# A change to a kernel

A Trainium2 kernel in raw Bass. Each change is traced through the code before it is run; then its result is given, and at the end why.

## The inputs

From the reference program:

~~~python
kernel_name = 'mk_decoder_postln_d1_seqx_r4_95dfd9'
~~~

The reference program's inputs, by name, type and shape:

~~~text
x: float32 [16, 256, 512]
ctx_2048: float32 [16, 256, 512]
L0_attn_Wq: float32 [512, 512]
L0_attn_Wk: float32 [512, 512]
L0_attn_Wv: float32 [512, 512]
L0_attn_Wo: float32 [512, 512]
L0_attn_bo: float32 [512]
L0_attn_lq1: float32 [16]
L0_attn_lq2: float32 [16]
L0_attn_lk1: float32 [16]
L0_attn_lk2: float32 [16]
L0_xattn_decay: float32 [1, 16, 1]
L0_ffn_W_fc: float32 [2048, 512]
L0_ffn_W_proj: float32 [512, 2048]
~~~

## The kernel

This version passes the check below. Parts that the changes do not touch are left out, as marked.

~~~python
import itertools
from contextlib import ExitStack
import concourse.bass as bass
from concourse import mybir
import numpy as np
F32 = mybir.dt.float32
F32R = mybir.dt.float32r
BF16 = mybir.dt.bfloat16
I32 = mybir.dt.int32
ALU = mybir.AluOpType
ACT = mybir.ActivationFunctionType
AX = mybir.AxisListType.X
P = 128
B, S, D = 16, 256, 512
T = B * S
SB = 512
NSB = T // SB
TT = SB // P
KC = D // P
H = 16
HD = D // H
QD = HD // 2
LANES = P // H
G = SB // LANES
HID = 2048
HC = HID // P
WGROUP = 64
FMAX = float(np.finfo(np.float32).max)
FEPS = float(np.finfo(np.float32).eps)
LN_EPS = 1e-5
LAM_INIT = 0.8 - 0.6 * float(np.exp(-0.3 * 12))
QSCALE = float(QD) ** -0.5
SCAN_SCALE = 2.0 ** -20
SCAN_CLAMP = 2.0 ** 59
SCAN_VAR_MAX = FMAX / D * SCAN_SCALE ** 2
RSQRT_MAGIC = 1597463007.0
def at(i, per, k):
    return i * per + k
def lane_slot(t):
    return (t % 4) * 2 + t // 4
def later(i):
    return not (isinstance(i, int) and i == 0)
# ... lines 43 to 49 stand in the diff
    wo_scr = nc.dram_tensor("wo_scr", [2, P, KC, D], F32, kind="Internal").ap()
    d_scr = nc.dram_tensor("d_scr", [P, 4, G // 4 * H], F32, kind="Internal").ap()
    w1_scr = nc.dram_tensor("w1_scr", [NSB, P, 2 * D], F32, kind="Internal").ap()
    w2_scr = nc.dram_tensor("w2_scr", [NSB, P, 2 * D], F32, kind="Internal").ap()
    with ExitStack() as stack:
# ... lines 55 to 62 stand in the diff
                spot[r] = region[r]
        def sb(r, name, shape, dt):
            size = int(np.prod(shape[1:])) * (2 if dt == BF16 else 4)
            where = spot[r]
            spot[r] += (size + 31) // 32 * 32
            return nc.alloc_sbuf_tensor_at(name, shape, dt, offset=where)
        ident = sb("s", "ident", [P, P], F32)
        ones = sb("s", "ones", [P, 1], F32)
        lvec = sb("s", "lvec", [P, 4, QD], F32)
        lprod = sb("s", "lprod", [P, 2, QD], F32)
        lsum = sb("s", "lsum", [P, 2], F32)
        lexp = sb("s", "lexp", [P, 2], F32)
        lam = sb("s", "lam", [P, 1], F32)
        row_max = sb("s", "row_max", [P, 2, G // 2], F32)
        row_sum = sb("s", "row_sum", [P, 2, G // 2], F32)
        row_inv = sb("s", "row_inv", [P, 2, G // 2], F32)
        o_ms = sb("s", "o_ms", [P, G], F32)
        o_rs = sb("s", "o_rs", [P, G], F32)
        blk = sb("s", "blk", [P, P], BF16)
        spot_s = spot["s"]
        gscale = sb("s", "gscale", [P, 2 * D], BF16)
        spot["s"] = spot_s
        late_sq = sb("s", "late_sq", [P, SB], F32)
        neg_half = sb("s", "neg_half", [P, TT], F32)
        three_halves = sb("s", "three_halves", [P, G], F32)
        pt1 = sb("s", "pt1", [P, G], F32)
        pt2 = sb("s", "pt2", [P, G], F32)
        stats = sb("s", "stats", [P, TT, 6], F32)
        o_stats = sb("s", "o_stats", [P, TT, 6], F32)
        moments = sb("s", "moments", [P, TT, 2], F32)
        ln_x = sb("s", "ln_x", [P, TT], F32)
        ln_rs = sb("s", "ln_rs", [P, TT], F32)
        h_ms = sb("s", "h_ms", [P, TT], F32)
        h_rs = sb("s", "h_rs", [P, TT], F32)
        dec = sb("s", "dec", [P, KC], F32)
        wh = sb("x", "wh", [P, 3, KC, D], F32R)
        wl = sb("x", "wl", [P, 3, KC, D], F32R)
        xth = sb("x", "xth", [P, 2, KC, SB], F32R)
        spot_x = spot["x"]
# ... lines 102 to 119 stand in the diff
        spot["c"] += G * H * 4
        wo_lo = sb("c", "wo_lo", [P, KC, D], F32R)
        spot["c"] -= KC * D * 4
        wo_raw = sb("c", "wo_raw", [P, KC, D], F32)
        wo_hi = sb("c", "wo_hi", [P, KC, D], F32R)
        restart()
        woh = sb("x", "woh", [P, KC, D], F32R)
        wol = sb("x", "wol", [P, KC, D], F32R)
        spot_x = spot["x"]
        ot = sb("x", "ot", [P, KC, SB], F32)
        spot["x"] = spot_x
        otl = sb("x", "otl", [P, KC, SB], F32R)
        oth = sb("x", "oth", [P, KC, SB], F32R)
        late = sb("x", "late", [P, 4, G // 2, 2 * H], F32)
        spot["x"] -= 4 * G * H * 4
        dbd_q = sb("x", "dbd_q", [P, LANES, G // 4, H], F32)
        spot_x = spot["x"]
        late_dt = sb("x", "late_dt", [P, G, H], F32)
        spot["x"] = spot_x
        vo = sb("x", "vo", [P, HD, G], F32)
        xb = sb("x", "xb", [P, TT, D], F32)
        x2n = sb("x", "x2n", [P, TT, D], F32)
        cx = sb("x", "cx", [P, KC, SB], F32)
        x2h = sb("x", "x2h", [P, KC, SB], F32R)
        bob = sb("x", "bob", [P, D], F32)
# ... lines 145 to 151 stand in the diff
        h_sq = sb("c", "h_sq", [P, 2, SB], F32)
        h_acc = sb("c", "h_acc", [P, SB], F32)
        x2c = sb("c", "x2c", [P, TT, D], F32)
        res = sb("c", "res", [P, TT, D], F32)
        spot["c"] -= G * H * 4
        late_neg = sb("c", "late_neg", [P, G // 2, 2 * H], F32)
        ps_f = stack.enter_context(nc.psum_tensor("ps_f", [P, 2, 512], F32))
        ps_s = stack.enter_context(nc.psum_tensor("ps_s", [P, 4, 512], F32))
        ps_o = stack.enter_context(nc.psum_tensor("ps_o", [P, 512], F32))
        ps_t = stack.enter_context(nc.psum_tensor("ps_t", [P, 512], F32))
        id_set = sem("id_set")
        const_ok = sem("const_ok")
        lam_ld, lam_step, lam_exp = sem("lam_ld"), sem("lam_step"), sem("lam_exp")
        wraw_ld = [sem(f"wraw_ld{m}") for m in range(4)]
        wtr_hi, wtr_lo, wo_wr = (sem(n) for n in ("wtr_hi", "wtr_lo", "wo_wr"))
        zeroed = sem("zeroed")
        passed = sem("passed")
        xa_ld = sem("xa_ld")
        wq_part = [sem(f"wq_part{k}") for k in range(KC - 1)]
# ... lines 171 to 177 stand in the diff
        d_wr, dbd_q_ld = sem("d_wr"), sem("dbd_q_ld")
        s_ps = sem("s_ps")
        s_neg, s_y, s_add, s_max, s_cap = (sem(n) for n in ("s_neg", "s_y", "s_add", "s_max", "s_cap"))
        s_sub, s_exp, s_sum = sem("s_sub"), sem("s_exp"), sem("s_sum")
        s_inv, s_p1, s_p2, s_diff = sem("s_inv"), sem("s_p1"), sem("s_p2"), sem("s_diff")
        av_ps = sem("av_ps")
        av_cp, av_sq = sem("av_cp"), sem("av_sq")
        o_red = sem("o_red")
        o_seed, o_root = sem("o_seed"), sem("o_root")
        n_root, m_root, m2_root = sem("n_root"), sem("m_root"), sem("m2_root")
        o_done = sem("o_done")
        o_rdy = sem("o_rdy")
        wt_ld = sem("wt_ld")
        wt_b, wt_sg = sem("wt_b"), sem("wt_sg")
        wt_ps = sem("wt_ps")
        wt_gs, wt_pn = sem("wt_gs"), sem("wt_pn")
        wt_md, wt_qs = sem("wt_md"), sem("wt_qs")
        wt_wr = sem("wt_wr")
        wo_ld, bo_ld, dec_ld = (sem(n) for n in ("wo_ld", "bo_ld", "dec_ld"))
        w1_ld = [sem(f"w1_ld{n}") for n in range(2)]
        w2_ld = [sem(f"w2_ld{n}") for n in range(2)]
        ot_ld, xb_ld, cx_ld = sem("ot_ld"), sem("xb_ld"), sem("cx_ld")
        ot_hi, ot_lo = sem("ot_hi"), sem("ot_lo")
        xb_bias = sem("xb_bias")
        cx_sq = sem("cx_sq")
        scanned = sem("scanned")
        rs_ps = sem("rs_ps")
        op_ps = sem("op_ps")
        y_done, y_st = sem("y_done"), sem("y_st")
        n_step = sem("n_step")
        x1_done = sem("x1_done")
        z_done, z_cap, z_st = sem("z_done"), sem("z_cap"), sem("z_st")
# ... lines 210 to 235 left out
        LATE = NSB - 1
        def is_late(i):
            return isinstance(i, int) and i == LATE
        def mix_bank(i, c):
            return ps_t[:] if is_late(i) else ps_o[:]
        def o_tile(i):
            return vo if is_late(i) else o_sb
        def o_squares(i):
            return late_sq if is_late(i) else o_sq
# ... lines 245 to 248 left out
        def half(r):
            return slice(r * D, (r + 1) * D)
        def proj_bank(i, t):
            return ps_o[:] if later(i) else (ps_f[:, 0, :], ps_f[:, 1, :], ps_t[:], ps_o[:])[t]
# ... lines 253 to 261 left out
                body(h * 2 + 1, 1, True, True)
            body(NSB - 2, 0, True, True)
            body(NSB - 1, 1, True, True)
        LAG = 3
        AT_CTX = [0, 1, 2, 3]
        AT_PROJ = [2, 3, 4, 5]
        AT_SCAN = [7, 8, 9, 10]
        AT_OUT = 9
        LATE_CLEAN = {1: 1, 6: 2, 9: 3}
        LATE_SHIFT = {0: 0, 4: 1, 11: 2}
        LATE_EXP = {(0, 1): 0, (0, 5): 1, (0, 13): 2, (1, 0): 3}
        LATE_SECOND = {1: (0,), 2: (1, 3)}
        LATE_MIX = {(2, 11): 0, (3, 1): 1, (3, 4): 2, (4, 1): 3}
        LATE_ORDER = (0, 2, 1, 3)
        def phase_b(eng, body):
            body(0, True, False, True)
            for i in range(1, NSB - 2):
                body(i, True, True, True)
            body(NSB - 2, True, True, False)
            body(NSB - 1, False, True, False)
        block = stack.enter_context(nc.Block())
        @block.sync
        def _(sp):
            def wo_write():
                sp.wait_ge(wtr_hi, 16)
                sp.wait_ge(wtr_lo, 16)
                for part in range(2):
                    sp.dma_start(wo_scr[part], (wo_hi, wo_lo)[part][:].bitcast(F32)).then_inc(wo_wr, 16)
            def hold(*waits):
                for n, (signal, value) in enumerate(waits):
                    if n and not isinstance(value, int):
                        sp.sem_inc(passed, 1)
# ... lines 294 to 322 stand in the diff
                for t in lanes:
                    sp.dma_start(dbd[H * t:H * (t + 1), t, :, :],
                                 dt[H * t:H * (t + 1), :, :]).then_inc(dbd_ld, 16)
            def o_write(i):
                hold((o_done, at(i, 4, 4)))
                sp.dma_start(o_scr[i].rearrange("t (a e) g -> (t a) e g", e=HD), o_tile(i)[:]).then_inc(o_wr, 16)
            def late_spill():
                sp.wait_ge(d_tr, LATE + 1)
# ... lines 331 to 337 stand in the diff
                                 v_scr[LATE, t].rearrange("(h e) g -> h e g", e=HD)).then_inc(v2_ld, 16)
            def dbd_q_load(c):
                if c == 0:
                    sp.wait_ge(zeroed, 3)
                else:
                    sp.wait_ge(av_ps, at(LATE, 16, 4 * c))
                for t in range(LANES):
                    sp.dma_start(dbd_q[H * t:H * (t + 1), t, :, :].rearrange("p g h -> p (g h)"),
                                 d_scr[H * t:H * (t + 1), c, :]).then_inc(dbd_q_ld, 16)
            def x_load(i, par):
                hold((f_ps, at(i - 1, 12, 0)) if later(i - 1) else (xa_ld, 16))
                sp.dma_start(x_raw[:, par, :, :], xt_in[i]).then_inc(xa_ld, 16)
            def cx_load(i):
                sp.dma_start(cx[:], ctx_in[i]).then_inc(cx_ld, 16)
            def w_load(i, u):
                if u:
                    hold((wt_wr, at(i, 32, 16)))
                    sp.dma_start(w_in[:].rearrange("p (r d) -> p r d", d=D), proj_in[i]).then_inc(wt_ld, 16)
                    return
                if later(i):
                    hold((wt_wr, at(i, 32, 0)))
                sp.dma_start(w_in[:].rearrange("p (k n) -> p k n", k=KC), fc_in[i]).then_inc(wt_ld, 16)
            def w_write(i, u):
                hold((wt_qs, at(i, 4, 2 * u + 2)))
                sp.dma_start((w1_scr, w2_scr)[u][i], w_in[:]).then_inc(wt_wr, 16)
            def qkvo_load(m):
                sp.dma_start(weight_raw(m), w_qkvo[m]).then_inc(wraw_ld[m], 16)
            for k in range(KC):
                sp.dma_start(w_raw[:, 0, k, :], w_qkvo[0, :, k, :]).then_inc((*wq_part, wraw_ld[0])[k], 16)
                sp.dma_start(x_raw[:, 0, k, :], xt_in[0, :, k, :]).then_inc((*x_part, xa_ld)[k], 16)
            qkvo_load(1)
            w_load(0, 0)
# ... lines 370 to 372 left out
            for n, l in enumerate((lq1, lk1, lq2, lk2)):
                sp.dma_start(lvec[:, n, :], l.rearrange("(a n) -> a n", a=1).to_broadcast([P, QD])).then_inc(lam_ld, 16)
# ... lines 375 to 378 left out
            def body(i, par, do_2, do_1):
                if isinstance(i, int) and i == NSB - 1:
                    hold((f_ps, at(i, 12, 0)))
                    cx_load(0)
                    sp.dma_start(xb[:], x_t[0]).then_inc(xb_ld, 16)
                elif later(i):
                    x_load(i + 1, 1 - par)
                if do_2:
                    dbd_load(i - 2)
                if later(i):
                    w_write(i - 1, 1)
                    w_load(i, 0)
                if do_1:
                    second_half_load(i - 1)
                if do_1:
                    v2_load(i - 1)
                w_write(i, 0)
                w_load(i, 1)
                first_half_load(i)
                if not later(i):
                    wo_write()
                if do_2:
                    o_write(i - 2)
            phase_a(sp, body)
            def ot_load(i):
                for c in range(KC):
                    sp.dma_start(ot[:, c, :].rearrange("p (t g) -> p t g", g=G),
                                 o_scr[i, :, c * P:(c + 1) * P, :].rearrange("t p g -> p t g")).then_inc(ot_ld, 16)
            def w1_load(n):
                part = slice(n * NSB // 2, (n + 1) * NSB // 2)
                sp.dma_start(w1[:, part, :, :].rearrange("p i k n -> p i (k n)").bitcast(F32),
                             w1_scr[part].rearrange("i p n -> p i n")).then_inc(w1_ld[n], 16)
            def w2_load(n):
                part = slice(n * NSB // 2, (n + 1) * NSB // 2)
                sp.dma_start(w2[:, n * HC // 2:(n + 1) * HC // 2, :].rearrange("p (i r) d -> p i (r d)", r=2).bitcast(F32),
                             w2_scr[part].rearrange("i p n -> p i n")).then_inc(w2_ld[n], 16)
            dbd_load(NSB - 2, range(0, LANES, 2))
            hold((f_ps, at(NSB, 12, 0)), (wo_wr, 32), (o_wr, 16))
# ... lines 417 to 423 stand in the diff
            hold((av_ps, at(NSB - 1, 16, 0)), (wt_wr, at(NSB, 32, 0)))
            w2_load(0)
            hold((op_ps, TT))
            ot_load(1)
            hold((s_ps, at(NSB, 16, 0)))
            w1_load(0)
            w1_load(1)
            w2_load(1)
            hold((rs_ps, TT))
            cx_load(1)
            hold((x2_done, TT))
            sp.dma_start(xb[:], x_t[1]).then_inc(xb_ld, 16)
            o_write(NSB - 2)
            def body_b(i, prep, fin):
                if i == 2:
                    late_spill()
                    dbd_q_load(0)
                if i == 3:
                    dbd_q_load(2)
                    dbd_q_load(3)
                if prep:
                    hold((op_ps, at(i, TT, 2 * TT)), (o_wr, at(i, 16, 48)))
                    ot_load(i + 2)
                if fin:
                    hold((o2_done, at(i, TT, 0)))
                    sp.dma_start(out_t[i - 1], res[:]).then_inc(out_wr, 16)
                if prep:
                    hold((rs_ps, at(i, TT, 2 * TT)))
                    cx_load(i + 2)
                    hold((x2_done, at(i, TT, 2 * TT)))
                    sp.dma_start(xb[:], x_t[i + 2]).then_inc(xb_ld, 16)
                if i == 2:
                    dbd_q_load(1)
                if i == 4:
                    o_write(LATE)
# ... lines 459 to 462 left out
            body_b(NSB - 1, False, True)
            for t in (0, 2):
                hold((o2_done, at(NSB - 1, TT, t + 2)))
                sp.dma_start(out_t[NSB - 1][:, t:t + 2, :], res[:, t:t + 2, :]).then_inc(out_wr, 16)
            sp.wait_ge(out_wr, 16 * (NSB + 1))
        @block.tensor
        def _(pe):
            pe.wait_ge(id_set, 2)
            def project(i, n, par):
                if n >= 2 or later(i):
                    pe.wait_ge(f_ev, at(i, 12, n - 1))
                if n == 0 and later(i):
                    pe.wait_ge(xt_lo, at(i, KC, KC))
                cols = slice((n % 4) * P, (n % 4 + 1) * P)
                for k in range(KC):
                    if n % 4 == 0 and not later(i):
                        pe.wait_ge(wtr_lo, n + k + 1)
                    for w, xx in ((wh, xth), (wh, xtl), (wl, xth)):
                        last = nc.tensor.matmul(ps_f[:, n % 2, :], w[:, n // 4, k, cols], xx[:, par, k, :],
                                                start=(k == 0 and xx is xth and w is wh),
                                                stop=(k == KC - 1 and w is wl))
                last.then_inc(f_ps, 1)
            def scores(i, c, first, end):
                if first == 0:
                    if c % 2 == 0:
                        pe.wait_ge(qbd_ld, at(i, 256, 128 * (c // 2 + 1)))
                    if c == 0:
                        pe.wait_ge(k2_ld, at(i, 16, 16))
                    if c >= 2 or later(i):
                        pe.wait_ge(s_y, at(i, 4, c - 1))
                for n in range(first, end):
                    gq, j = n // 4, n % 4
# ... lines 495 to 501 stand in the diff
            def mix(i, c, first, end):
                if first == 0:
                    if c == 0:
                        pe.wait_ge(dbd_ld, at(i, 128, 128))
                        pe.wait_ge(v2_ld, at(i, 128, 128))
                        pe.wait_ge(wt_gs, at(i + 1, 4, 4))
                    if c >= 1 or later(i):
                        pe.wait_ge(av_cp, at(i, 4, c))
                for n in range(first, end):
                    gq, jj = n // 4, n % 4
                    b8, b7 = jj // 2, jj % 2
                    last = nc.tensor.matmul(mix_bank(i, c)[32 * jj:32 * (jj + 1), gq * P:(gq + 1) * P],
                                            v2[:, :, jj * 16 + 4 * c + gq],
                                            dbd[:, :, (4 * c + gq) * 4 + b7 * 2 + b8, :],
                                            start=True, stop=True)
                    if gq == 3:
                        last.then_inc(av_ps, 1)
            def late_mix(i, c):
                pe.wait_ge(dbd_q_ld, 128 * (c + 1))
                if c == 0:
                    pe.wait_ge(v2_ld, at(LATE, 128, 128))
                if c == 0:
                    pe.wait_ge(z_done, at(i + 1, TT, TT - 1))
                elif c == 2:
                    pe.wait_ge(av_cp, at(LATE, 4, 2))
                else:
                    pe.wait_ge(m_step, i)
                for n in range(G // 4):
                    gq, jj = n // 4, n % 4
                    b8, b7 = jj // 2, jj % 2
                    last = nc.tensor.matmul(mix_bank(LATE, c)[32 * jj:32 * (jj + 1), gq * P:(gq + 1) * P],
                                            vo[:, :, jj * 16 + 4 * c + gq],
# ... lines 534 to 537 left out
            def w_sums(i, u, r):
# ... lines 539 to 542 left out
                elif u or r or later(i):
# ... lines 544 to 547 left out
            def project_first():
                for k in range(KC):
                    pe.wait_ge(wtr_lo, k + 1)
                    pe.wait_ge(xt_lo, k + 1)
                    for n in range(2):
                        for w, xx in ((wh, xth), (wh, xtl), (wl, xth)):
                            last = nc.tensor.matmul(ps_f[:, n, :], w[:, 0, k, n * P:(n + 1) * P], xx[:, 0, k, :],
# ... lines 555 to 558 left out
            def body(i, par, do_2, do_1):
                for n in range(12):
                    if later(i) or n >= 2:
                        project(i, n, par)
                    elif n == 0:
# ... lines 564 to 572 left out
            def out_project(i, t, beside=None):
                if t == 0:
# ... lines 575 to 578 left out
                    if not later(i):
                        pe.wait_ge(wo_ld, 32)
                        pe.wait_ge(f_ev, at(NSB, 12, 0))
                elif later(i):
                    pe.wait_ge(y_done, at(i, TT, t))
                elif t == 2:
                    pe.wait_ge(wt_gs, 4 * NSB)
                elif t == 3:
                    pe.wait_ge(av_cp, 4 * (NSB - 1))
                rows = slice(t * P, (t + 1) * P)
                for k in range(KC):
                    for a, w in ((oth, woh), (oth, wol), (otl, woh)):
                        last = nc.tensor.matmul(proj_bank(i, t), a[:, k, rows], w[:, k, :],
# ... lines 592 to 597 left out
            def scan_transpose(i, t):
# ... lines 599 to 603 left out
                elif t == 1:
# ... lines 605 to 623 left out
            def up(i, j):
# ... lines 625 to 631 left out
                for k in range(KC):
                    for xx in (x2h, x2l):
                        last = nc.tensor.matmul(ps_f[:, j % 2, :], w1[:, j // 2, k, (j % 2) * P:(j % 2 + 1) * P], xx[:, k, :],
                                                start=(k == 0 and xx is x2h), stop=(k == KC - 1 and xx is x2l))
                last.then_inc(f1_ps, 1)
            def down(i, j):
# ... lines 638 to 641 left out
                elif j == 0:
# ... lines 643 to 688 left out
            def body_b(i, prep, fin, ahead):
                for j in range(HC):
# ... lines 691 to 693 left out
                    if prep and j == HC - 2:
                        if i == 2:
                            pe.wait_ge(av_cp, at(LATE, 4, 1))
# ... lines 697 to 702 left out
                    if prep:
                        if j in AT_PROJ:
                            out_project(i + 1, AT_PROJ.index(j))
                        if j in AT_SCAN:
                            if i in (3, 4) and j == AT_SCAN[0]:
                                pe.wait_ge(av_cp, at(LATE, 4, i))
                            scan_transpose(i + 1, AT_SCAN.index(j))
                if not prep:
                    down_last()
                    return
                for j in range(HC - LAG, HC):
                    if j < HC - 1:
                        x2_transpose(i + 1, j - HC + LAG + 2)
                    down(i, j)
            phase_b(pe, body_b)
        @block.scalar
        def _(act):
            def w_upper(m, k):
                if m == 0:
                    act.wait_ge((*wq_part, wraw_ld[0])[k], 16)
                elif k == 0:
                    act.wait_ge(wraw_ld[m], 16)
                nc.scalar.activation(weight_part(m, k, wh, 0), weight_raw(m)[:, k, :], ACT.Copy,
                                     scale=QSCALE if m == 0 else 1.0).then_inc(wtr_hi, 1)
            def x_upper(i, par, k):
                if not later(i):
                    act.wait_ge((*x_part, xa_ld)[k], 16)
                elif k == 0:
                    act.wait_ge(xa_ld, at(i, 16, 16))
                nc.scalar.activation(xth[:, par, k, :], x_raw[:, par, k, :], ACT.Copy).then_inc(xt_hi, 1)
            for k in range(KC):
                w_upper(0, k)
                x_upper(0, 0, k)
            for k in range(KC):
# ... lines 737 to 757 stand in the diff
                nc.scalar.activation(y, y, ACT.Exp).then_inc(s_exp, 1)
            def mixed(i, c):
                act.wait_ge(av_cp, at(i, 4, c + 1))
                if c >= 1:
                    act.wait_ge(o_red, at(i, 4, c))
                nc.scalar.activation(o_squares(i)[:].rearrange("p (j g e) -> p j g e", j=4, e=HD),
                                     o_chunk(i, c).rearrange("p e j g -> p j g e"), ACT.Square).then_inc(av_sq, 1)
            def w_abs(i, u):
                act.wait_ge(wt_ld, at(i, 32, 16 * (u + 1)))
                if u or later(i):
                    act.wait_ge(wt_qs, at(i, 4, 2 * u))
                nc.scalar.activation(w_b[:], w_in[:], ACT.Abs).then_inc(wt_b, 1)
            def w_sign(i, u):
                act.wait_ge(wt_b, at(i, 2, u + 1))
                nc.scalar.activation(w_in[:], w_in[:], ACT.Sign).then_inc(wt_sg, 1)
            def body(i, par, do_2, do_1):
                for n in range(12):
                    f_copy(i, n)
                    if not later(i) and n < 8:
                        w_upper(2 + n // 4, n % 4)
                    if do_1 and n in (1, 3, 8, 11):
                        exps(i - 1, (1, 3, 8, 11).index(n))
                    if n == 2:
                        w_abs(i, 0)
                        w_sign(i, 0)
                    if do_2 and n in (4, 5, 6):
                        mixed(i - 2, n - 4)
                    if do_2 and n == 6:
                        mixed(i - 2, 3)
                    if n == 7 and not (isinstance(i, int) and i == NSB - 1):
                        for k in range(KC):
                            x_upper(i + 1, 1 - par, k)
                    if n == 9:
                        w_abs(i, 1)
                    if n == 10:
                        w_sign(i, 1)
                if not later(i):
                    act.wait_ge(lam_step, 2)
                    nc.scalar.activation(lexp[:], lsum[:], ACT.Exp).then_inc(lam_exp, 1)
            phase_a(act, body)
            def out_upper(i):
                act.wait_ge(ot_ld, at(i, 64, 64))
                if later(i):
                    act.wait_ge(op_ps, at(i, TT, 0))
                nc.scalar.activation(oth[:], ot[:], ACT.Copy).then_inc(ot_hi, 1)
            def ctx_square(i, k):
                if k == 0:
                    act.wait_ge(cx_ld, at(i, 16, 16))
                    if later(i):
                        act.wait_ge(rs_ps, at(i, TT, 0))
                nc.scalar.activation(cx[:, k, :], cx[:, k, :], ACT.Square).then_inc(cx_sq, 1)
# ... lines 809 to 816 stand in the diff
                nc.scalar.activation(x2h[:, :, t * P:(t + 1) * P],
                                     x2_bank(i, t).rearrange("p (k t) -> p k t", k=KC),
                                     ACT.Copy).then_inc(xx_hi, 1)
            def hidden(i, j):
                act.wait_ge(f1_ps, at(i, HC, j + 1))
                if j >= 1 or later(i):
                    act.wait_ge(h_done, at(i, HC, j))
                nc.scalar.activation(r_sb[:], ps_f[:, j % 2, :], ACT.Relu).then_inc(r_done, 1)
                act.wait_ge(r_done, at(i, HC, j + 1))
                if j >= 4 or later(i):
                    act.wait_ge(hh_done, at(i, HC, j - 3))
                    act.wait_ge(hl_done, at(i, HC, j - 3))
                    act.wait_ge(hq_done, at(i, HC, j - 3))
                nc.scalar.activation(h_sb[:, j % 4, :], r_sb[:], ACT.Square).then_inc(h_done, 1)
                act.wait_ge(h_done, at(i, HC, j + 1))
                if j >= 4 or later(i):
                    act.wait_ge(f2_ps, at(i, HC, j - 3))
                nc.scalar.activation(hh[:, j % 4, :], h_sb[:, j % 4, :], ACT.Copy).then_inc(hh_done, 1)
            def hidden_square(i, j):
                if j >= 2:
                    act.wait_ge(ha_done, at(i, HC - 1, max(j - 2, 1)))
                elif later(i):
                    act.wait_ge(ha_done, at(i, HC - 1, j - 1))
                nc.scalar.activation(h_sq[:, j % 2, :], h_sb[:, j % 4, :], ACT.Square).then_inc(hq_done, 1)
            act.wait_ge(d_tr, NSB - 1)
            for t in range(1, LANES, 2):
                act.dma_start(dbd[H * t:H * (t + 1), t, :, :],
                              dt[H * t:H * (t + 1), :, :]).then_inc(dbd_ld, 16)
            mixed(NSB - 2, 0)
            mixed(NSB - 2, 1)
            out_upper(0)
            mixed(NSB - 2, 2)
# ... lines 849 to 854 left out
            def body_b(i, prep, fin, ahead):
                for j in range(HC):
# ... lines 857 to 871 left out
                    if (i, j) in LATE_EXP:
                        exps(LATE, LATE_EXP[i, j])
                    if (i, j - 1) in LATE_MIX:
                        mixed(LATE, LATE_MIX[i, j - 1])
                    if j == (6 if later(i) else 9):
# ... lines 877 to 881 left out
                        nc.scalar.activation(x2c[:], x2n[:], ACT.Copy).then_inc(x2_cp, 1)
# ... lines 883 to 888 left out
                for t in range(TT):
                    if not prep:
                        act.wait_ge(f2_tile, t + 1)
                    nc.scalar.activation(res[:, t, :], ps_s[:, t, :], ACT.Copy).then_inc(f2_ev, 1)
            phase_b(act, body_b)
        @block.vector
        def _(v):
# ... lines 896 to 922 left out
            def soft_first(i, c):
                y = sc[:, c % 2, :, :]
                mx = row_max[:, c % 2, :]
                v.wait_ge(s_ps, at(i, 16, 4 * (c + 1)))
# ... lines 927 to 967 left out
            def late_turn(c):
                v.wait_ge(s_ps, at(LATE, 16, 4 * (c + 1)))
# ... lines 970 to 972 left out
            def late_clean(c):
                y = late[:, c, :, :]
                if c == 0:
                    v.wait_ge(s_y, at(LATE, 4, 4))
                    v.wait_ge(wt_qs, 4 * NSB)
                nc.vector.tensor_scalar(late_neg[:], y, 0.0, -FMAX, ALU.min, ALU.max).then_inc(s_neg, 1)
                v.wait_ge(s_neg, at(LATE, 4, c + 1))
                nc.vector.scalar_tensor_tensor(out=y, in0=y, scalar=0.0, in1=late_neg[:], op0=ALU.max,
                                               op1=ALU.add).then_inc(s_add, 1)
            def late_shift(c):
                y = late[:, c, :, :]
                mx = row_max[:, c % 2, :]
                v.wait_ge(s_add, at(LATE, 4, c + 1))
                nc.vector.tensor_reduce(out=mx, in_=y, op=ALU.max, axis=AX).then_inc(s_max, 1)
                v.wait_ge(s_max, at(LATE, 4, c + 1))
                nc.vector.tensor_scalar(mx, mx, FMAX, None, ALU.min).then_inc(s_cap, 1)
                v.wait_ge(s_cap, at(LATE, 4, c + 1))
# ... lines 990 to 992 left out
            def late_second(c):
                n, s, gh = LATE_ORDER.index(c), c // 2, c % 2
                inv = row_inv[:, c % 2, :]
                v.wait_ge(s_exp, at(LATE, 4, c + 1))
                nc.vector.tensor_reduce(out=row_sum[:, c % 2, :], in_=late[:, c, :, :], op=ALU.add,
                                        axis=AX).then_inc(s_sum, 1)
                v.wait_ge(s_sum, at(LATE, 4, n + 1))
                nc.vector.reciprocal(inv, row_sum[:, c % 2, :]).then_inc(s_inv, 1)
                v.wait_ge(s_inv, at(LATE, 4, n + 1))
# ... lines 1002 to 1009 left out
                v.wait_ge(s_p1, at(LATE, 2, gh + 1))
                v.wait_ge(s_p2, at(LATE, 2, gh + 1))
                first = late[:, gh, :, 0:H]
                nc.vector.tensor_tensor(first, first, kept, ALU.subtract).then_inc(s_diff, 1)
            def late_diff_turn():
                v.wait_ge(s_diff, at(LATE, 2, 2))
# ... lines 1016 to 1033 left out
            def square_sum(i, c):
                v.wait_ge(av_sq, at(i, 4, c + 1))
                nc.vector.tensor_reduce(out=o_ms[:].rearrange("p (j g) -> p j g", j=4)[:, :, 4 * c:4 * (c + 1)],
                                        in_=o_squares(i)[:].rearrange("p (j g e) -> p j g e", j=4, e=HD), op=ALU.add,
                                        axis=AX).then_inc(o_red, 1)
            def rms_seed(i):
# ... lines 1040 to 1042 left out
                nc.vector.tensor_scalar(o_ms[:], o_ms[:], HALF_UNIT / HD, HALF_UNIT * LN_EPS, ALU.mult,
# ... lines 1044 to 1129 left out
            def scan(i, chunks):
                for k in chunks:
                    v.wait_ge(cx_sq, at(i, TT, k + 1))
                    for b in range(SB // S):
# ... lines 1134 to 1218 left out
            def body_b(i, prep, fin, ahead):
# ... lines 1220 to 1225 left out
                for j in range(HC):
# ... lines 1227 to 1262 left out
                    if (i, j) in LATE_MIX:
                        mixed_turn(LATE, LATE_MIX[i, j])
                    if (i, j - 2) in LATE_MIX:
                        square_sum(LATE, LATE_MIX[i, j - 2])
                    if (i, j) == (4, 4):
                        rms_seed(LATE)
# ... lines 1269 to 1295 left out
        def _(pool):
            nc.gpsimd.memset(ident[:], 0.0).then_inc(id_set, 1)
            pool.wait_ge(id_set, 1)
            nc.gpsimd.affine_select(out=ident[:], in_=ident[:], compare_op=ALU.not_equal, fill=1.0, base=0,
# ... lines 1300 to 1309 left out
            nc.gpsimd.memset(qbd[:], 0.0).then_inc(zeroed, 1)
            nc.gpsimd.memset(dbd[:], 0.0).then_inc(zeroed, 1)
            def o_scale(i, *windows):
# ... lines 1313 to 1325 left out
                for part in range(4):
                    if windows:
                        pool.wait_ge(*windows[part])
                    rows = slice(HD // 4 * part, HD // 4 * (part + 1))
                    nc.gpsimd.tensor_tensor(o_tile(i)[:, rows, :], o_tile(i)[:, rows, :],
                                            o_rs[:].unsqueeze(1).to_broadcast([P, HD // 4, G]), ALU.mult).then_inc(o_done, 1)
# ... lines 1332 to 1353 left out
            def late_clear():
                pool.wait_ge(d_tr, LATE + 1)
# ... lines 1356 to 1366 left out
            def out_root(i):
                root(m2_step, at(i, 2, 2), ln_x, ln_rs, m2_root)
            pool.wait_ge(bo_ld, 16)
            for t in range(TT):
                add_bias(0, t)
            x1_root(0)
            x2_root(0)
            o_scale(NSB - 2)
            def body_b(i, prep, fin, ahead):
                if prep:
                    if fin:
                        pool.wait_ge(f2_ps, at(i, HC, -1))
                    for t in range(TT):
                        add_bias(i + 1, t)
                if fin:
                    hidden_root(i - 1)
                if i == 2:
                    late_clear()
                if fin:
                    out_root(i - 1)
                if prep:
                    x1_root(i + 1)
                if i == 4:
                    o_scale(LATE)
                if prep:
                    x2_root(i + 1)
            phase_b(pool, body_b)
            hidden_root(NSB - 1)
            for r in range(2):
                pair = slice(2 * r, 2 * r + 2)
                pool.wait_ge(m2_step, at(NSB - 1, 2, 2 * r + 2))
                nc.gpsimd.tensor_tensor(ln_rs[:, pair], ln_x[:, pair], neg_half[:, pair], ALU.pow).then_inc(m2_root, 1)
# ... lines 1399 to 1408 stand in the diff
    arrays["ctx_turned"] = turned(inputs["ctx_2048"])
    arrays["qkvo"] = qkvo.reshape(4, KC, P, D).transpose(0, 2, 1, 3)
    arrays["fc_turned"] = inputs["L0_ffn_W_fc"].reshape(NSB, 2 * P, KC, P).transpose(0, 3, 2, 1)
    arrays["proj_turned"] = inputs["L0_ffn_W_proj"].reshape(D, NSB, 2, P).transpose(1, 3, 2, 0)
    return {name: np.ascontiguousarray(a) for name, a in arrays.items()}
def kernel(**inputs):
    import concourse.bacc as bacc
    from concourse.bass_utils import run_bass_kernel_spmd
    nc = bacc.Bacc("TRN2", target_bir_lowering=False, num_devices=1)
    arrays = {f"in_{name}": a for name, a in layouts({n: np.asarray(a) for n, a in inputs.items()}).items()}
    ap = {name[3:]: nc.dram_tensor(name, a.shape, mybir.dt.from_np(a.dtype), kind="ExternalInput").ap()
          for name, a in arrays.items()}
    out = nc.dram_tensor("out_y", (B, S, D), F32, kind="ExternalOutput").ap()
    program(nc, ap["x"], ap["x_turned"], ap["ctx_turned"], ap["qkvo"], *(ap[n] for n in INPUTS[1:]),
            ap["fc_turned"], ap["proj_turned"], out)
    result = run_bass_kernel_spmd(nc, [arrays], core_ids=[0])
    return result.results[0]["out_y"]
~~~

## The check

Each version is built for the chip and then run in the instruction-level simulator with its race detector on. The run must end, and the outputs must be finite and agree with the reference within bounds. A version can fail by a data race, a semaphore race, a deadlock, NaN or inf, wrong values, a read of memory that it has not written, or a refusal by the build. The simulator fills memory that was never written with NaN and refuses most reads of bytes that still belong to an earlier tile.

## Change 1, to the kernel above

~~~diff
--- before.py
+++ after.py
@@ -43,7 +43,7 @@
 def program(nc, x_in, xt_in, ctx_in, w_qkvo, bo, lq1, lq2, lk1, lk2, decay, fc_in, proj_in, out):
     x_t = x_in.rearrange("b s d -> (b s) d").rearrange("(i t p) d -> i p t d", i=NSB, p=P)
     out_t = out.rearrange("b s d -> (b s) d").rearrange("(i t p) d -> i p t d", i=NSB, p=P)
-    q_scr = nc.dram_tensor("q_scr", [NSB, D, SB], F32, kind="Internal").ap()
+    q_scr = nc.dram_tensor("q_scr", [NSB, 2, P, LANES, 2 * G], F32, kind="Internal").ap()
     k_scr = nc.dram_tensor("k_scr", [NSB, LANES, D, G], F32, kind="Internal").ap()
     v_scr = nc.dram_tensor("v_scr", [NSB, LANES, D, G], F32, kind="Internal").ap()
     o_scr = nc.dram_tensor("o_scr", [NSB, LANES, D, G], F32, kind="Internal").ap()
@@ -55,8 +55,8 @@
         def sem(name):
             return stack.enter_context(nc.semaphore(name))
         base = (nc.sbuf_base + 31) // 32 * 32
-        region = {"x": base, "y": base + 90 * 1024, "z": base + 122 * 1024,
-                  "c": base + 154 * 1024, "s": base + 202 * 1024}
+        region = {"x": base, "y": base + 92 * 1024, "z": base + 124 * 1024,
+                  "c": base + 156 * 1024, "s": base + 202 * 1024}
         spot = dict(region)
         def restart():
             for r in "xyzc":
@@ -102,18 +102,23 @@
         x_raw = sb("x", "x_raw", [P, 2, KC, SB], F32)
         spot["x"] = spot_x
         xtl = sb("x", "xtl", [P, 2, KC, SB], F32R)
-        f_sb = sb("x", "f_sb", [P, 3, SB], F32)
+        spot_x = spot["x"]
+        q_sb = sb("x", "q_sb", [P, 2, SB, 2], F32)
+        spot["x"] = spot_x
+        f_sb = sb("x", "f_sb", [P, 4, SB], F32)
         w_in = sb("x", "w_in", [P, 2 * D], F32)
-        qbd = sb("y", "qbd", [P, LANES, H, G], F32)
+        qbd = sb("y", "qbd", [P, LANES, H // 2, G, 2], F32)
         dbd = sb("z", "dbd", [P, LANES, G, H], F32)
         k2 = sb("c", "k2", [P, 2 * H, G], F32)
         v2 = sb("c", "v2", [P, HD, G], F32)
         sc = sb("c", "sc", [P, 2, G // 2, 2 * H], F32)
         st = sb("c", "st", [P, G // 2, 2 * H], F32)
         p1 = sb("c", "p1", [P, G, H], F32)
+        o_sb = sb("c", "o_sb", [P, HD, G], F32)
+        spot_c = spot["c"]
+        o_sq = sb("c", "o_sq", [P, SB], F32)
+        spot["c"] = spot_c
         dt = sb("c", "dt", [P, G, H], F32)
-        o_sb = sb("c", "o_sb", [P, HD, G], F32)
-        o_sq = sb("c", "o_sq", [P, SB], F32)
         w_b = sb("c", "w_b", [P, 2 * D], BF16)
         restart()
         w_raw = sb("c", "w_raw", [P, 3, KC, D], F32)
@@ -145,7 +150,7 @@
         x2l = sb("x", "x2l", [P, KC, SB], F32R)
         w1 = sb("y", "w1", [P, NSB, KC, 2 * P], F32R)
         w2 = sb("z", "w2", [P, HC, D], F32R)
-        r_sb = sb("c", "r_sb", [P, SB], F32)
+        r_sb = sb("x", "r_sb", [P, SB], F32)
         h_sb = sb("c", "h_sb", [P, 4, SB], F32)
         hh = sb("c", "hh", [P, 4, SB], F32R)
         hl = sb("c", "hl", [P, 4, SB], F32R)
@@ -171,7 +176,7 @@
         x_part = [sem(f"x_part{k}") for k in range(KC - 1)]
         xt_hi, xt_lo = sem("xt_hi"), sem("xt_lo")
         f_ps, f_ev = sem("f_ps"), sem("f_ev")
-        f_wr = [sem(f"f_wr{n}") for n in range(3)]
+        f_wr = [sem(f"f_wr{n}") for n in range(4)]
         qbd_ld = sem("qbd_ld")
         k2_ld, v2_ld, dbd_ld = sem("k2_ld"), sem("v2_ld"), sem("dbd_ld")
         d_tr, o_wr = sem("d_tr"), sem("o_wr")
@@ -294,29 +299,32 @@
                     sp.wait_ge(signal, value)
                 if not isinstance(waits[-1][1], int):
                     sp.sem_inc(passed, 1)
-            def f_written(i, chunks):
-                return [(f_wr[n % 3], at(i, 64, 16 * (n // 3 + 1))) for n in chunks]
+            def q_written(i, s):
+                return [(f_wr[2 * s], at(i, 48, 16))]
+            def k_written(i):
+                return [(f_wr[n], at(i, 48 - 16 * (n % 2), 32 - 16 * (n % 2))) for n in range(4)]
+            def v_written(i):
+                return [(f_wr[n], at(i, 48 - 16 * (n % 2), 48 - 16 * (n % 2))) for n in range(4)]
             def q_load(i, s):
                 for t in range(LANES):
-                    sp.dma_start(qbd[H * t:H * (t + 1), lane_slot(t), :, :],
-                                 q_scr[i, s * 256:(s + 1) * 256, t * G:(t + 1) * G]
-                                 .rearrange("(d a) g -> d a g", a=H)).then_inc(qbd_ld, 16)
+                    sp.dma_start(qbd[H * t:H * (t + 1), lane_slot(t), :, :, :].rearrange("p a g r -> p a (g r)"),
+                                 q_scr[i, s, :, t, :].rearrange("(d a) n -> d a n", a=H // 2)).then_inc(qbd_ld, 16)
             def k2_load(i):
                 sp.dma_start(k2[:], k_scr[i].rearrange("t (d h) g -> (t d) h g", h=2 * H)).then_inc(k2_ld, 16)
             def v2_load(i):
                 hold(*([(av_ps, at(i, 16, 0))] if later(i) else []),
-                     *f_written(i, (9, 10, 11)))
+                     *v_written(i))
                 for t in range(LANES):
                     at_t = H * (2 * (t % 4) + t // 4)
                     sp.dma_start(v2[at_t:at_t + H, :, :],
                                  v_scr[i, t].rearrange("(h e) g -> h e g", e=HD)).then_inc(v2_ld, 16)
             def first_half_load(i):
                 hold(*([(s_ps, at(i, 16, 0))] if later(i) else [(zeroed, 2)]),
-                     *f_written(i, (0, 1, 5, 6, 7)))
+                     *q_written(i, 0), *k_written(i))
                 k2_load(i)
                 q_load(i, 0)
             def second_half_load(i):
-                hold((s_ps, at(i, 16, 8)), *f_written(i, (2, 3)))
+                hold((s_ps, at(i, 16, 8)), *q_written(i, 1))
                 q_load(i, 1)
             def dbd_load(i, lanes=range(LANES)):
                 hold((d_tr, i + 1))
@@ -331,7 +339,7 @@
                 sp.dma_start(d_scr[:].rearrange("p c n -> p (c n)"),
                              late_dt[:].rearrange("p g h -> p (g h)")).then_inc(d_wr, 16)
                 sp.wait_ge(d_wr, 16)
-                hold(*f_written(LATE, (9, 10, 11)))
+                hold(*v_written(LATE))
                 for t in range(LANES):
                     at_t = H * (2 * (t % 4) + t // 4)
                     sp.dma_start(vo[at_t:at_t + H, :, :],
@@ -417,7 +425,7 @@
             ot_load(0)
             sp.dma_start(woh[:].bitcast(F32), wo_scr[0]).then_inc(wo_ld, 16)
             sp.dma_start(wol[:].bitcast(F32), wo_scr[1]).then_inc(wo_ld, 16)
-            hold((f_wr[0], at(NSB, 64, 0)))
+            hold((f_wr[0], at(NSB, 48, 0)))
             sp.dma_start(bob[:], bo.rearrange("(a n) -> a n", a=1).to_broadcast([P, D])).then_inc(bo_ld, 16)
             second_half_load(NSB - 1)
             w_write(NSB - 1, 1)
@@ -495,7 +503,7 @@
                     g = j * 16 + (c % 2) * 8 + gq
                     last = nc.tensor.matmul(ps_s[32 * j:32 * (j + 1), 2 * (c % 2) + gq // 4,
                                                  (gq % 4) * P:(gq % 4 + 1) * P],
-                                            k2[:, :, g], qbd[:, :, :, g].rearrange("p a b -> p (a b)"),
+                                            k2[:, :, g], qbd[:, :, :, g, :].rearrange("p l a r -> p (l a) r"),
                                             start=True, stop=True)
                     if gq == 7:
                         last.then_inc(s_ps, 1)
@@ -737,21 +745,31 @@
                 w_upper(1, k)
             def f_copy(i, n):
                 act.wait_ge(f_ps, at(i, 12, n + 1))
-                if n >= 3 or later(i):
-                    act.wait_ge(f_wr[n % 3], at(i, 64, 16 * (n // 3)))
+                if n < 4 and n % 2 == 0 and later(i):
+                    act.wait_ge(f_wr[n], at(i, 48, 0))
+                    act.wait_ge(f_wr[n + 1], at(i, 32, 0))
+                if 4 <= n < 8 and n % 2 == 0:
+                    act.wait_ge(f_wr[n % 4], at(i, 48, 16))
+                if n >= 8:
+                    act.wait_ge(f_wr[n % 4], at(i, 48 - 16 * (n % 2), 32 - 16 * (n % 2)))
                 rows = slice((n % 4) * P, (n % 4 + 1) * P)
-                if n < 8:
-                    nc.scalar.activation(f_sb[:, n % 3, :], ps_f[:, n % 2, :], ACT.Copy).then_inc(f_ev, 1)
+                if n < 4:
+                    nc.scalar.activation(q_sb[:, n // 2, :, n % 2], ps_f[:, n % 2, :], ACT.Copy).then_inc(f_ev, 1)
+                elif n < 8:
+                    nc.scalar.activation(f_sb[:, n % 4, :], ps_f[:, n % 2, :], ACT.Copy).then_inc(f_ev, 1)
                 else:
-                    nc.scalar.activation(f_sb[:, n % 3, :].rearrange("p (l m g) -> p l m g", l=LANES, m=4),
+                    nc.scalar.activation(f_sb[:, n % 4, :].rearrange("p (l m g) -> p l m g", l=LANES, m=4),
                                          ps_f[:, n % 2, :].rearrange("p (m l g) -> p l m g", l=LANES, m=4),
                                          ACT.Copy).then_inc(f_ev, 1)
+                if n in (0, 2):
+                    return
                 act.wait_ge(f_ev, at(i, 12, n + 1))
                 if n < 4:
-                    act.dma_start(q_scr[i, rows, :], f_sb[:, n % 3, :]).then_inc(f_wr[n % 3], 16)
+                    act.dma_start(q_scr[i, n // 2].rearrange("p t n -> p (t n)"),
+                                  q_sb[:, n // 2, :, :].rearrange("p n r -> p (n r)")).then_inc(f_wr[n - 1], 16)
                 else:
                     act.dma_start((k_scr, v_scr)[n // 8][i, :, rows, :].rearrange("t f g -> f t g"),
-                                  f_sb[:, n % 3, :].rearrange("p (t g) -> p t g", g=G)).then_inc(f_wr[n % 3], 16)
+                                  f_sb[:, n % 4, :].rearrange("p (t g) -> p t g", g=G)).then_inc(f_wr[n % 4], 16)
             def exps(i, c):
                 act.wait_ge(s_sub, at(i, 4, c + 1))
                 y = late[:, c, :, :] if is_late(i) else sc[:, c % 2, :, :]
@@ -809,8 +827,8 @@
             def x2_upper(i, t):
                 act.wait_ge(xx_ps, at(i, TT, t + 1))
                 if t == 0 and not later(i):
-                    for n in range(3):
-                        act.wait_ge(f_wr[n], at(NSB, 64, 0))
+                    for n in range(4):
+                        act.wait_ge(f_wr[n], at(NSB, 48 - 16 * (n % 2), 0))
                     act.wait_ge(wt_wr, at(NSB, 32, 0))
                 if t == 0 and later(i):
                     act.wait_ge(f1_ps, at(i, HC, 0))
@@ -1399,10 +1417,12 @@
 INPUTS = ["x", "L0_attn_bo", "L0_attn_lq1", "L0_attn_lq2", "L0_attn_lk1", "L0_attn_lk2", "L0_xattn_decay"]
 def turned(a):
     return a.reshape(NSB, SB, KC, P).transpose(0, 3, 2, 1)
-def head_columns(w, order):
-    return w.T.reshape(D, H, QD, 2).transpose(0, *order).reshape(D, D)
+def q_columns(w):
+    return w.T.reshape(D, H // 2, 2, QD, 2).transpose(0, 4, 2, 3, 1).reshape(D, D)
+def k_columns(w):
+    return w.T.reshape(D, H, QD, 2).transpose(0, 2, 3, 1).reshape(D, D)
 def layouts(inputs):
-    qkvo = np.stack([head_columns(inputs["L0_attn_Wq"], (3, 2, 1)), head_columns(inputs["L0_attn_Wk"], (2, 3, 1)),
+    qkvo = np.stack([q_columns(inputs["L0_attn_Wq"]), k_columns(inputs["L0_attn_Wk"]),
                      inputs["L0_attn_Wv"].T, inputs["L0_attn_Wo"].T])
     arrays = {name: inputs[name] for name in INPUTS}
     arrays["x_turned"] = turned(inputs["x"])
~~~

### Trace

**Step 1. The hunks.**
- `q_scr` becomes [NSB, 2, P, LANES, 2G], which is [8, 2, 128, 8, 128].
- Region x grows from 90 to 92 KiB. y, z and c start 2 KiB later, and s stays at 202 KiB.
- `q_sb` overlays `f_sb`, which goes from 3 to 4 slots. `qbd` is reshaped. `o_sb` moves before `dt`, and `o_sq` overlays `dt`.
- `r_sb` moves from c to the end of x in the second phase.
- `f_wr` has 4 semaphores. `q_written`, `k_written` and `v_written` replace `f_written`.
- `q_load`, the `bob` hold, the rhs of `scores`, `f_copy`, the waits of `x2_upper`, and the host column orders follow.

**Step 2. Space.** H=16, LANES=8, G=64, SB=512.
- First phase x: 24576·2 + 16384·2 + 8192 + 4096 = 94208 = 92 KiB, exact.
- y and z hold 32768 each (8·8·64·2·4 for `qbd`).
- c: 8192·3 + 4096·2 + 8192 + 4096 + 2048 = 47104 = 46 KiB, and 202−156 = 46.
- Second phase x: `woh` and `wol` 16384, `ot` 8192, `oth` 8192, `late` 16384, `xb`, `x2n`, `cx` and `x2h` 32768, `bob` 2048, `x2l` 8192, `r_sb` 2048: total 94208.
- Second phase c: 8192·5 + 4096 + 2048 = 47104.
- `late_neg` takes the last 4096 bytes, inside `res`. Everything fits to the byte.

**Step 3. Are the q columns consistent from host to matmul?** `reshape(D, H // 2, 2, QD, 2).transpose(0, 4, 2, 3, 1)` gives column s·256 + r·128 + d·8 + a, with head h = 2a + r. Chunk n therefore has s = n//2, r = n%2 and partition d·8 + a. `q_sb[:, n // 2, :, n % 2]` puts token u at 2u + r. The DMA writes 1024 floats per partition as (t, g, r).

`q_load` reads `q_scr[i, s, :, t, :]` as "(d a) n -> d a n" with a=8, giving [16, 8, 128]. The destination `qbd[16t:16t+16, slot]` as "p a (g r)" is also [16, 8, 128]. In `scores`, l has stride 1024 and a has stride 128 with count 8, so (l a) merges. The columns are l·16 + 2a + r = l·16 + h, the old order. `k_columns` keeps transpose (0, 2, 3, 1). The values agree.

**Step 4. Is the new rhs legal?** It is [128, 64, 2] against an output of 128 columns. `mix` already passes the three-dimensional `dbd[:, :, x, :]` against a 128-column output, so a shaped rhs of matching size is accepted. The partition dimension is untouched. The ScalarE write at a step of 2 floats in SBUF is an ordinary element step. The memset of `qbd` has one partition dimension and four contiguous free dimensions, and the SBUF page of the Trainium skill describes an operand as a 4-D element pattern beside the channel count.

**Step 5. `f_wr` counts.** The q DMA at n=1 increments `f_wr[0]`, and the one at n=3 increments `f_wr[2]`. The DMAs of n=4..11 increment `f_wr[n % 4]`. Per trip: [0] 48, [1] 32, [2] 48, [3] 32.
- i=0: n=4 waits `f_wr[0]`≥16 before overwriting slot 0. Slots 0 and 1 together are `q_sb[:, 0]`, so n=5 is covered too. n=6 waits `f_wr[2]`≥16 for slots 2 and 3. n=8 waits [0]≥32, n=9 [1]≥16, n=10 [2]≥32, n=11 [3]≥16.
- i=1: n=0 waits [0]≥48 and [1]≥32; n=2 waits [2]≥48 and [3]≥32.
- i=7: n=0 waits 336 and 224, in the same pattern.

Could two DMAs in flight share a count, which the DMA page of the Trainium skill warns about? Each DMA on a semaphore is issued only after ACT saw the previous one's full count, so no partial mix can meet a wait.

**Step 6. SP waits.** `q_written(i,0)` needs [0]≥48i+16. `k_written` needs 48i+32, 32i+16, 48i+32 and 32i+16, which are exactly n=4..7. `v_written` needs the full trip. `q_written(i,1)` needs [2]≥48i+16, the n=3 DMA. All match.

**Step 7. The early return for n in (0, 2).** The DMA at n=1 follows `act.wait_ge(f_ev, at(i, 12, n + 1))` = 12i+2, which includes n=0's copy. `f_ev` still gets 12 per trip, so `project` is unaffected. At n=4 ACT waits only on DMAs it has already issued; no cycle appears.

**Step 8. `o_sq` over `dt`.** Is `dt` of block i−2 still being read when `mixed(i-2, 0)` writes `o_sq`? `mixed` waits `av_cp`, which follows `av_ps`, and `mix` waited `dbd_ld` at(i, 128, 128), all eight lanes landed. That closes the read.

Does `dt` of i−1 get written over live squares? `mixed(i-2, 3)` stands at n=6 on ACT, while `exps(i-1, 2)` and `exps(i-1, 3)` stand at n=8 and n=11. The difference needs those later halves, so the ACT write comes first. The place of `square_sum` against the `dt` write on VectorE is left out.

**Step 9. `wo_hi` now lies at c+36864..45056, over `o_sb`'s tail and `dt`.** Before, `dt` lay under `wo_lo`, which is read by the same pair of DMAs on `wo_wr`. The VectorE wait on it is left out. A sound wait for either part is 32, and that covers both.

**Step 10. Second-phase overlays.** `bob` lies at 81920..83968, slot 0, and holds `f_wr[0]`≥384, the full total. `x2l` lies over slots 1 to 3 and the first half of `w_in`; `r_sb` lies over the second half. `x2_upper` on ACT waits 384, 256, 384 and 256 plus `wt_wr`≥256. `r_sb` is written later on ACT.

`h_sb` covers `k2` and `hh` covers `v2`. `hidden` follows `f1_ps`, which needs `w1`, loaded after SP held all of `s_ps` and `av_ps` through block 6. `x2c` and `res` touched `o_sb` before and still do; the waits near line 877 are left out.

**Step 11. `late_neg` at 43008..47104 now covers the second half of `dt`.** Can `late_clean(0)` overwrite `dt` of block 6 while the `dbd` DMAs read it? It waits `s_y` of all late scores and `wt_qs` 32. Neither names `dbd_ld`. The tail order on PE and VectorE is left out. The late scores need `second_half_load(NSB - 1)`, issued well after `dbd_load(NSB - 2)`. `out_project(0, 3)` in the same prologue needs all four `av_cp` of block 6. The order is likely, and no printed line contradicts it.

**Step 12. Weighing.** Layout, counts and space all close. The riskiest new access is `o_sq` over `dt`; its printed side is closed by `pe.wait_ge(dbd_ld, at(i, 128, 128))` ahead of `av_cp`. What remains is the unseen VectorE order around `late_neg` and `dt`, where a data race would be the form of failure. The forecast is a pass.

Verdict before the run: it passes the check (chance of passing: 82 in 100).

### Result

The version passed the check. It also gave the right result on a Trainium2 chip.

## Why change 1 passed

A near version failed with a data race:

~~~text
RaceCondition: Single-core race (core 0)
WRITE(late_neg_124) without proper synchronization with prior op READ(o_ms_59) which is Pool instruction #191, but this WRITE is only synchronized with Pool instructions through #181.
Prior Instruction I-12613 :  PL TensorTensor wait:S[o_root]>=81 out=[dt.float32@pt2_67_set:[[64, 128], [1, 64]]] in=[dt.float32@pt1_66_set:[[64, 128], [1, 64]], dt.float32@o_ms_59_set:[[64, 128], [1, 64]]] op=AluOpType.mult  update:S[o_root]++1
[cut]
~~~

From that version to this one:

~~~diff
--- before.py
+++ after.py
@@ -115,9 +115,9 @@
         st = sb("c", "st", [P, G // 2, 2 * H], F32)
         p1 = sb("c", "p1", [P, G, H], F32)
+        o_sb = sb("c", "o_sb", [P, HD, G], F32)
         spot_c = spot["c"]
         o_sq = sb("c", "o_sq", [P, SB], F32)
         spot["c"] = spot_c
         dt = sb("c", "dt", [P, G, H], F32)
-        o_sb = sb("c", "o_sb", [P, HD, G], F32)
         w_b = sb("c", "w_b", [P, 2 * D], BF16)
         restart()
@@ -159,5 +159,5 @@
         x2c = sb("c", "x2c", [P, TT, D], F32)
         res = sb("c", "res", [P, TT, D], F32)
-        spot["c"] -= G * H * 2
+        spot["c"] -= G * H * 4
         late_neg = sb("c", "late_neg", [P, G // 2, 2 * H], F32)
         ps_f = stack.enter_context(nc.psum_tensor("ps_f", [P, 2, 512], F32))
~~~

The likeliest break was `late_neg`. Region c ends at c+47104, where region s begins (202−156 = 46 KiB). Moving `r_sb` to x makes `res` end there too, at 38912..47104, so `spot["c"] -= G * H * 4` steps back 4096 bytes. `late_neg`, 4096 bytes long, then fits at 43008..47104.

The near version stepped back `G * H * 2` = 2048. Its `late_neg` lay at 45056..49152, 2048 bytes into s. From `ident` through `row_inv` s uses 1792 bytes, so `o_ms` is 1792..2048, the last bytes overrun. The message names that pair: the `late_neg` write against a Pool read of `o_ms`, ordered only through Pool #181 while the read is #191. That this write and the prior read of shared bytes need an order comes from the message; the overlap comes from the offsets.

The other hunk likely belongs to the cure. With `dt` before `o_sb`, `o_sb` would occupy 36864..45056, and the corrected `late_neg` would cover its tail. `o_sb` of block 6 is still scaled by `o_scale(NSB - 2)` and stored by `o_write(NSB - 2)` in the second phase. With `o_sb` at 32768..40960, `late_neg`, which lies inside `res`, meets the second half of `dt` and beside it `w_b`, and not `o_sb`. That half-corrected layout was not run.

The trace in hindsight. The forecast was right. Step 2 decided it: 47104 bytes in c, with `late_neg` in the last 4096, is the sum the near version breaks; recounted, it holds. Step 11 places `late_neg` at 43008..47104 correctly, but names only `dt`; it also covers `w_b` at 45056..47104, where `late_clean(0)` waits `wt_qs` for 4 * NSB. Steps 8, 9, 10 and 11 rested partly on left-out lines: the place of `square_sum`, the VectorE wait on `wo_wr`, the waits near `x2c`, and the tail order ahead of `late_clean`. The pass shows the race detector found no fault in those orders; the unseen lines that give them stay unnamed.

To carry over. When a change shortens a hand-placed memory region and a buffer is placed by stepping back from its end, check in bytes that the step back is at least the buffer's size, and then which live buffer lies under its new place.
